# Rescheduling the pool engine's norm and dispatch work, and spreading the end-of-loop routing work of the last units over the pool, scalar, vector and tensor queues

A Trainium2 kernel in raw Bass, reviewed for correctness before it was run.

## The reference

~~~python
import numpy as np
import jax
import jax.numpy as jnp
def _softmax(x, axis=-1):
    return jax.nn.softmax(x, axis=axis)
def _gelu(x):
    return jax.nn.gelu(x, approximate=True)
def _silu(x):
    return jax.nn.silu(x)
def _sigmoid(x):
    return jax.nn.sigmoid(x)
def _layernorm(x, axis=-1, eps=1e-05):
    m = jnp.mean(x, axis=axis, keepdims=True)
    v = jnp.var(x, axis=axis, keepdims=True)
    return (x - m) / jnp.sqrt(v + eps)
def _scatter_add(tgt, idx, src, axis=0):
    return tgt.at[idx].add(src)
def _segment_sum(src, seg, n):
    return jax.ops.segment_sum(src, seg, n)
kernel_name = 'mk_xattn_ffn_d1_seqx_r8_839012'
def setup_inputs(seed: int=0):
    np.random.seed(seed)
    _w = jnp.asarray
    def _rec_inputs():
        import jax
        import jax.numpy as jnp
        _rk = jax.random.key(seed)
        x = 7.22e-05 + 1 * jax.random.normal(jax.random.fold_in(_rk, 1), (32, 128, 128), jnp.float32)
        _lenS = 128 - jax.random.randint(jax.random.fold_in(_rk, 7), (32,), 0, max(1, 128 // 4) + 1, jnp.int32)
        _lenS2 = 128 - jax.random.randint(jax.random.fold_in(_rk, 8), (32,), 0, max(1, 128 // 4) + 1, jnp.int32)
        _ctx_1024P = jax.random.normal(jax.random.fold_in(_rk, 11), (32, 16, 128), jnp.float32)
        _ctx_1024c = jax.random.dirichlet(jax.random.fold_in(_rk, 511), 0.3 * jnp.ones((16,), jnp.float32), (32, 128))
        _ctx_1024t = jnp.einsum('bsk,bkd->bsd', _ctx_1024c, _ctx_1024P)
        _ctx_1024t = _ctx_1024t * jax.lax.rsqrt(jnp.mean(jnp.square(_ctx_1024t)) + 1e-12) * 0.953939
        ctx_1024 = 4.13588e-05 + 0.999923 * (_ctx_1024t + 0.3 * jax.random.normal(jax.random.fold_in(_rk, 611), (32, 128, 128), jnp.float32))
        return (x, ctx_1024)
    x, ctx_1024 = _rec_inputs()
    def _L0_xattn_setup():
        import jax, jax.numpy as jnp
        import numpy as np
        H = 16
        def _forward(queries, keys, values, Wq, bq, Wk, bk, Wv, bv, Wo, bo):
            N, L, _ = queries.shape
            q = (queries @ Wq + bq).reshape(N, L, H, -1)
            k = (keys @ Wk + bk).reshape(N, L, H, -1)
            v = (values @ Wv + bv).reshape(N, L, H, -1)
            qp = jax.nn.elu(q) + 1.0
            kp = jax.nn.elu(k) + 1.0
            D = qp.shape[-1]
            K = v.shape[-1]
            def step(sums, inp):
                q_t, k_t, v_t = inp
                sums = sums + jnp.einsum('bhd,bhk->bhdk', k_t, v_t)
                out_t = jnp.einsum('bhdk,bhd->bhk', sums, q_t)
                return (sums, out_t)
            init = jnp.zeros((N, H, D, K), qp.dtype)
            xs = (jnp.swapaxes(qp, 0, 1), jnp.swapaxes(kp, 0, 1), jnp.swapaxes(v, 0, 1))
            _, res = jax.lax.scan(step, init, xs)
            res = jnp.swapaxes(res, 0, 1)
            Z = jnp.cumsum(qp, axis=1)
            out = (res / Z).reshape(N, L, -1)
            return out @ Wo + bo
        key = jax.random.key(seed)
        ks = jax.random.split(key, 8)
        N, L, dm = (4, 256, 128)
        scale = 0.02
        rn = lambda k, shape: jax.random.normal(k, shape, dtype=jnp.float32)
        return {'queries': rn(ks[0], (N, L, dm)), 'keys': rn(ks[1], (N, L, dm)), 'values': rn(ks[2], (N, L, dm)), 'Wq': rn(ks[3], (dm, dm)) * scale, 'bq': jnp.zeros((dm,), jnp.float32), 'Wk': rn(ks[4], (dm, dm)) * scale, 'bk': jnp.zeros((dm,), jnp.float32), 'Wv': rn(ks[5], (dm, dm)) * scale, 'bv': jnp.zeros((dm,), jnp.float32), 'Wo': rn(ks[6], (dm, dm)) * scale, 'bo': jnp.zeros((dm,), jnp.float32)}
    _L0_xattn_all = _L0_xattn_setup()
    _L0_xattn_in = {k: v for k, v in _L0_xattn_all.items() if k in ('Wq', 'bq', 'Wk', 'bk', 'Wv', 'bv', 'Wo', 'bo')}
    del _L0_xattn_all
    def _L0_ffn_setup():
        import jax, jax.numpy as jnp
        import numpy as np
        E, K = (8, 2)
        key = jax.random.key(seed)
        ks = jax.random.split(key, 5)
        B, S, H, I = (2, 128, 128, 512)
        scale_h = 1.0 / np.sqrt(H)
        scale_i = 1.0 / np.sqrt(I)
        return {'hidden_states': jax.random.normal(ks[0], (B, S, H), jnp.float32), 'conf_w': jax.random.normal(ks[1], (E, H), jnp.float32) * 0.1 * scale_h, 'conf_b': jnp.zeros((E,), jnp.float32), 'gate_w': jax.random.normal(ks[2], (E, I, H), jnp.float32) * scale_h, 'up_w': jax.random.normal(ks[3], (E, I, H), jnp.float32) * scale_h, 'down_w': jax.random.normal(ks[4], (E, H, I), jnp.float32) * scale_i, 'wealth': jnp.ones((E,), jnp.float32)}
    _L0_ffn_all = _L0_ffn_setup()
    _L0_ffn_in = {k: v for k, v in _L0_ffn_all.items() if k in ('conf_w', 'conf_b', 'gate_w', 'up_w', 'down_w', 'wealth')}
    del _L0_ffn_all
    return {'x': x, 'ctx_1024': ctx_1024, 'L0_xattn_Wq': _L0_xattn_in['Wq'], 'L0_xattn_bq': _L0_xattn_in['bq'], 'L0_xattn_Wk': _L0_xattn_in['Wk'], 'L0_xattn_bk': _L0_xattn_in['bk'], 'L0_xattn_Wv': _L0_xattn_in['Wv'], 'L0_xattn_bv': _L0_xattn_in['bv'], 'L0_xattn_Wo': _L0_xattn_in['Wo'], 'L0_xattn_bo': _L0_xattn_in['bo'], 'L0_ffn_conf_w': _L0_ffn_in['conf_w'], 'L0_ffn_conf_b': _L0_ffn_in['conf_b'], 'L0_ffn_gate_w': _L0_ffn_in['gate_w'], 'L0_ffn_up_w': _L0_ffn_in['up_w'], 'L0_ffn_down_w': _L0_ffn_in['down_w'], 'L0_ffn_wealth': _L0_ffn_in['wealth']}
def reference(x, ctx_1024, L0_xattn_Wq, L0_xattn_bq, L0_xattn_Wk, L0_xattn_bk, L0_xattn_Wv, L0_xattn_bv, L0_xattn_Wo, L0_xattn_bo, L0_ffn_conf_w, L0_ffn_conf_b, L0_ffn_gate_w, L0_ffn_up_w, L0_ffn_down_w, L0_ffn_wealth):
    import jax
    import jax.numpy as jnp
    def _L0_xattn_ref(queries, keys, values, Wq, bq, Wk, bk, Wv, bv, Wo, bo):
        import jax, jax.numpy as jnp
        import numpy as np
        H = 16
        def _forward(queries, keys, values, Wq, bq, Wk, bk, Wv, bv, Wo, bo):
            N, L, _ = queries.shape
            q = (queries @ Wq + bq).reshape(N, L, H, -1)
            k = (keys @ Wk + bk).reshape(N, L, H, -1)
            v = (values @ Wv + bv).reshape(N, L, H, -1)
            qp = jax.nn.elu(q) + 1.0
            kp = jax.nn.elu(k) + 1.0
            D = qp.shape[-1]
            K = v.shape[-1]
            def step(sums, inp):
                q_t, k_t, v_t = inp
                sums = sums + jnp.einsum('bhd,bhk->bhdk', k_t, v_t)
                out_t = jnp.einsum('bhdk,bhd->bhk', sums, q_t)
                return (sums, out_t)
            init = jnp.zeros((N, H, D, K), qp.dtype)
            xs = (jnp.swapaxes(qp, 0, 1), jnp.swapaxes(kp, 0, 1), jnp.swapaxes(v, 0, 1))
            _, res = jax.lax.scan(step, init, xs)
            res = jnp.swapaxes(res, 0, 1)
            Z = jnp.cumsum(qp, axis=1)
            out = (res / Z).reshape(N, L, -1)
            return out @ Wo + bo
        return _forward(queries, keys, values, Wq, bq, Wk, bk, Wv, bv, Wo, bo)
    def _L0_ffn_ref(hidden_states, conf_w, conf_b, gate_w, up_w, down_w, wealth):
        import jax, jax.numpy as jnp
        import numpy as np
        E, K = (8, 2)
        x = hidden_states
        confidences = jax.nn.sigmoid(jnp.einsum('bsh,eh->bse', x, conf_w) + conf_b)
        bids = confidences * wealth
        top_bids, selected_experts = jax.lax.top_k(bids, K)
        sorted_bids = -jnp.sort(-bids, axis=-1)
        payments = jnp.broadcast_to(sorted_bids[..., K:K + 1], top_bids.shape)
        routing_weights = jax.nn.softmax(top_bids, axis=-1)
        combine = jnp.sum(jax.nn.one_hot(selected_experts, E, dtype=x.dtype) * routing_weights[..., None], axis=2)
        def ffn(gw, uw, dw):
            g = jnp.einsum('bsh,ih->bsi', x, gw)
            u = jnp.einsum('bsh,ih->bsi', x, uw)
            return jnp.einsum('bsi,hi->bsh', jax.nn.silu(g) * u, dw)
        expert_out = jax.vmap(ffn)(gate_w, up_w, down_w)
        output = jnp.einsum('ebsh,bse->bsh', expert_out, combine)
        return output
    x = x + _L0_xattn_ref(_layernorm(x, axis=-1), ctx_1024, ctx_1024, L0_xattn_Wq, L0_xattn_bq, L0_xattn_Wk, L0_xattn_bk, L0_xattn_Wv, L0_xattn_bv, L0_xattn_Wo, L0_xattn_bo)
    x = x + _L0_ffn_ref(_layernorm(x, axis=-1), L0_ffn_conf_w, L0_ffn_conf_b, L0_ffn_gate_w, L0_ffn_up_w, L0_ffn_down_w, L0_ffn_wealth)
    return x
_drawn_inputs = setup_inputs
def setup_inputs(seed=0):
    import zlib
    import numpy as np
    out = dict(_drawn_inputs(seed))
    spreads = {'L0_xattn_bq': (0.0, 0.1),
     'L0_xattn_bk': (0.0, 0.608),
     'L0_xattn_bv': (0.0, 0.1),
     'L0_xattn_bo': (0.0, 0.1),
     'L0_ffn_conf_b': (0.0, 0.1),
     'L0_ffn_wealth': (1.0, 0.2)}
    factors = {'L0_xattn_Wk': 3.177}
    for name, (base, spread) in spreads.items():
        noise = np.random.default_rng([zlib.crc32(name.encode()), seed]).standard_normal(out[name].shape)
        drawn = base * np.exp(spread * noise) if base else spread * noise
        out[name] = jnp.asarray(drawn.astype(out[name].dtype))
    for name, factor in factors.items():
        out[name] = (out[name] * factor).astype(out[name].dtype)
    return out
~~~

## The kernel before

This version passed the check below.

Parts that the change does not touch are left out, as marked.

~~~python
import math
from contextlib import ExitStack
import concourse.bass as bass
from concourse import mybir
ALU = mybir.AluOpType
ACT = mybir.ActivationFunctionType
AX_X = mybir.AxisListType.X
F32 = mybir.dt.float32
F16 = mybir.dt.float16
BF16 = mybir.dt.bfloat16
U32 = mybir.dt.uint32
I32 = mybir.dt.int32
P = 128
WSCALE = 64.0
EPS = 1e-5
SEED_SCALE = -math.log(2.0) / 2 ** 23
LOWEST = -3.0e38
SEED_BIAS = -129.0 * math.log(2.0) - 0.0299
def attention_moe_kernel(nc, x_tok, ctx_t, qk_pack, vo_pack, bias_pack, w_pack, out_tok):
    L, NB, D = x_tok.shape
    E, _, I3 = w_pack.shape
    I = I3 // 3
    H, HD = 16, D // 16
    UB = 4
    UNITS = NB // UB
    UT = UB * L
    CH = 64
    NCH = UB * L // CH
    RG = 4
    RJ = 2 * RG
    SPAN = L + CH
    IC = I // P
    HC = IC // 2
    TOP = 2
    NT = NB * L
    TB = 2
    TT = TB * P
    REGION = NT + TT
    ROW = D + 2
    BLOCKS = (NT * TOP + E * (P - 1)) // P
    SINGLES = E + 1
    PAIRS = -(-(BLOCKS - SINGLES) // TB)
    TILES = PAIRS + SINGLES
    FULL_UNITS = UNITS - 2
    FULL = (FULL_UNITS * UT * TOP - E * (TT - 1)) // TT
    LATER = TILES - FULL
    LATER_PAIRS = PAIRS - FULL
    LAST_PAIRS = 7
    LAST_SINGLES = 2
    FIRST_PAIRS = PAIRS - LAST_PAIRS
    FIRST_SINGLES = SINGLES - LAST_SINGLES
    LAST = FIRST_PAIRS + FIRST_SINGLES
    LASTS = LAST_PAIRS + LAST_SINGLES
    GROUPS = ((LAST, 4), (TILES - LAST_SINGLES - 3, 6), (TILES - LAST_SINGLES - 1, 7))
    SEGS = 2 * E
    FAR = 4.0 * NT
    assert L == P and D == P and E == UNITS and HD == 8 and L == 2 * CH
    with ExitStack() as ctx:
        def sb(name, shape, dt=F32):
            return ctx.enter_context(nc.sbuf_tensor(name, shape, dt))
        def sem(name):
            return ctx.enter_context(nc.semaphore(name))
# ... lines 63 to 74 left out
        QK = 2 * P
        BIAS = QK + P + E
# ... lines 77 to 103 left out
        Z = sb("Z", [P, UT])
# ... lines 105 to 181 left out
        W = 3 * IC * P
        COLS = 2 * W
        w_both = sb("w_both", [P, E, 2, W], F16)
        w_flat = w_both[:].rearrange("p e h w -> p (e h w)")
        METAS = 8
# ... lines 187 to 217 left out
        BACK = UB * TOP * P
# ... lines 219 to 225 left out
        by_expert = nc.dram_tensor("by_expert", (E * REGION + TT, ROW), F32, kind="Internal").ap()
        by_expert_halves = by_expert.bitcast(F16)
        by_token = nc.dram_tensor("by_token", (NT * TOP, D), F32, kind="Internal").ap()
        low_banks = [ctx.enter_context(nc.psum_tensor(f"bank{i}", [P, 512], F32)) for i in range(2)]
        scores4 = ctx.enter_context(nc.psum_tensor("scores4", [P, RG, 512], F32))
        high_banks = [ctx.enter_context(nc.psum_tensor(f"bank{i}", [P, 512], F32)) for i in range(6, 8)]
# ... lines 232 to 333 left out
        FULL_TABLE = 11
        LAST_TABLE = 10
        TABLE = 23
        ROWS_AT = 20
        ROUTER = 8
        N_BIAS = 10
        PLAIN = 2
        N_EARLY = 13
        N_ZERO = 16
        N_IDENT = 17
        N_MADE = 37
        def units(body, last_body):
            for u in range(UNITS - 1):
                body(u, u % 2)
            last_body(UNITS - 1, (UNITS - 1) % 2)
        DVE_OUTS = [2, 3, 4, 5, 6]
        HALVES = [slice(UNITS * UB - UB, UNITS * UB - UB // 2), slice(UNITS * UB - UB // 2, UNITS * UB)]
# ... lines 351 to 381 left out
        def first(u):
            return isinstance(u, int) and u == 0
        def last(u):
            return isinstance(u, int) and u == UNITS - 1
        @block.sync
        def _(sp):
# ... lines 388 to 428 left out
            AT_ONCE = 8
# ... lines 430 to 456 left out
            SINGLES_AT = [FULL - 2 + 2 * j for j in range(SINGLES)]
# ... lines 458 to 498 left out
        def _(pool):
# ... lines 500 to 504 left out
            def rstd(mv_done, mv, ve, nm, ve_done, rs, rs_done, shift, shift_done, u):
                pool.wait_ge(mv_done, UB * (u + 1))
                pool.tensor_tensor(nm[:], zero[:], mv[:, :, 0], ALU.subtract).then_inc(ve_done, 1)
                pool.tensor_tensor(ve[:], mv[:, :, 1], eps[:], ALU.add).then_inc(ve_done, 1)
                pool.wait_ge(ve_done, 2 * u + 2)
                pool.tensor_tensor(rs[:], ve[:], minus_half[:], ALU.pow).then_inc(rs_done, 1)
                pool.wait_ge(rs_done, u + 1)
                pool.tensor_tensor(shift[:], nm[:], rs[:], ALU.mult).then_inc(shift_done, 1)
            def front(u):
                if u >= 1:
                    pool.wait_ge(xhat_done, UB * u)
                rstd(mv1_done, mv1, ve1, nm1, ve1_done, rstd1, rstd1_done, shift1, shift1_done, u)
            def tail(u):
                rstd(mv2_done, mv2, ve2, nm2, ve2_done, rstd2, rstd2_done, shift2, shift2_done, u)
            def tail_rows(u, par):
                pool.wait_ge(row_hi_done, u + 1)
                for s in range(TOP):
                    pool.tensor_tensor(row_halves[par][:, :, s, D:2 * D], x2hat[par][:], row_halves[par][:, :, s, 0:D], ALU.subtract).then_inc(row_lo_done, 1)
                if not first(u):
                    pool.wait_ge(id_next, u)
                pool.tensor_tensor(row_ids[par][:, :, :, D + 1], pair_id[:], unit_start[:], ALU.add).then_inc(row_id_done, 1)
            def dispatch(u, batches):
                if 0 in batches:
                    rows_ready(u)
                for b in batches:
                    for s in range(TOP):
                        scatter(u, b, s)
            def scatter(u, b, s):
                pool.indirect_dma_start(by_expert, bass.IndirectOffsetOnAxis(ap=rows_to[u % 2][:, s, b:b + 1], axis=0),
                                        token_rows[u % 2][:, b, s, :], None).then_inc(dispatched[u % 2], 16)
            def rows_ready(u):
                pool.wait_ge(row_lo_done, TOP * (u + 1))
                pool.wait_ge(weights_done, TOP * (u + 1))
                pool.wait_ge(rows_to_done, u + 1)
                pool.wait_ge(row_id_done, u + 1)
                pool.tensor_tensor(unit_start[:], unit_start[:], unit_ids[:], ALU.add).then_inc(id_next, 1)
            def body(u, par):
                if not last(u):
                    front(u + 1)
                if u >= 2:
                    tail_rows(u - 2, par)
                if last(u):
                    dispatch(u - 2, [0])
                if not first(u):
                    tail(u - 1)
                if u == UNITS - 2:
                    dispatch(u - 2, range(UB))
                elif u >= 2 and not last(u):
                    rows_ready(u - 2)
                    scatter(u - 2, 0, 0)
                    pool.wait_ge(off_done, UB * u + 3)
                    scatter(u - 2, 0, 1)
                    pool.wait_ge(x2T_copied, u)
                    scatter(u - 2, 1, 0)
                    pool.wait_ge(qk_done, 2 * (u + 2))
                    scatter(u - 2, 1, 1)
                    pool.wait_ge(lg_tanh, u)
                    scatter(u - 2, 2, 0)
                    pool.wait_ge(top_done, UB * u)
                    scatter(u - 2, 2, 1)
                    pool.wait_ge(off_done, UB * u + 4)
                    scatter(u - 2, 3, 0)
                    pool.wait_ge(av_done, UB * u + 4)
                    scatter(u - 2, 3, 1)
                elif u >= 2:
                    dispatch(u - 2, [1, 2, 3])
            made(pool.memset(ones[:], 1.0))
            made(pool.affine_select(ident[:], ones[:], [[1, P]], ALU.is_equal, 0.0, base=0, channel_multiplier=-1))
            made(pool.memset(minus_half[:], -0.5))
            made(pool.memset(eps[:], EPS))
            made(pool.memset(seed_bias[:], SEED_BIAS))
            made(pool.memset(half_one[:], 0.5))
            made(pool.memset(half_scale[:], 0.5 / WSCALE))
            made(pool.memset(zero[:], 0.0))
            made(pool.memset(forbid[:], 0.0))
# ... lines 580 to 584 left out
            made(pool.affine_select(headsel[:], headsel[:], [[4 * HD, RG], [HD, 4]], ALU.is_ge, 0.0, base=HD - 1, channel_multiplier=-1))
            front(0)
            made(pool.iota(iota8[:], [[1, E]], base=0, channel_multiplier=0, allow_small_or_imprecise_dtypes=True))
            made(pool.memset(ones_b[:], 1.0))
# ... lines 589 to 616 left out
            def biases():
# ... lines 618 to 627 left out
                part(pool.tensor_copy(bias_rows[0:1, :], bias_part[0][0:1, :]))
                part(pool.tensor_tensor(bias_rest, bias_given, bias_part[0], ALU.subtract))
                part(pool.tensor_copy(bias_part[1], bias_rest))
                part(pool.tensor_copy(bias_rows[32:33, :], bias_part[1][32:33, :]))
                part(pool.tensor_tensor(bias_rest, bias_rest, bias_part[1], ALU.subtract))
                part(pool.tensor_copy(bias_part[0], bias_rest))
                part(pool.tensor_copy(bias_rows[64:65, :], bias_part[0][64:65, :]))
                assert n[0] == N_BIAS, n[0]
            counts()
            body(0, 0)
            biases()
            for u in range(1, UNITS):
                body(u, u % 2)
            tail_rows(UNITS - 2, (UNITS - 2) % 2)
            dispatch(UNITS - 2, range(UB - 1))
            tail(UNITS - 1)
            dispatch(UNITS - 2, range(UB - 1, UB))
            def tile_step(i, k):
                pool.wait_ge(y_done, blocks(i + 1))
                for s in range(size(i)):
                    number = row_number[:, i % METAS, s, 1:2] if i < LAST else last_number[:, i - LAST, s, 1:2]
                    pool.indirect_dma_start(by_token, bass.IndirectOffsetOnAxis(ap=number, axis=0),
                                            y_sb[:, k, s, :], None, bounds_check=NT * TOP - 1,
                                            oob_is_err=False).then_inc(y_stored[k], 16)
                if i == 2:
                    tail_rows(UNITS - 1, (UNITS - 1) % 2)
                if 5 <= i < 5 + UB:
                    dispatch(UNITS - 1, [i - 5])
            tiles(pool, tile_step)
        @block.scalar
        def _(act):
            def weights(u, par, m):
                act.wait_ge(w_loaded[par][m], 16 * (u // 2) + 16)
                act.activation(w_both[:, u, 0, m * I:(m + 1) * I], w_raw[par][:, m, :], ACT.Copy, scale=WSCALE).then_inc(whi_done, 1)
            def norm(dst, u, rs, shift, done):
                for b in range(UB):
                    act.activation(dst[:, b, :], x_all[:, bass.ds(u * UB + b, 1), :].rearrange("p o d -> p (o d)"),
                                   ACT.Identity, bias=shift[:, b:b + 1], scale=rs[:, b:b + 1]).then_inc(done, 1)
            def front_norm(u):
                act.wait_ge(shift1_done, u + 1)
                if not first(u):
                    act.wait_ge(xT_ps, u)
                norm(xhat, u, rstd1, shift1, xhat_done)
            def tail_norm(u, par):
                act.wait_ge(shift2_done, u + 1)
                if u >= 2:
                    act.wait_ge(row_lo_done, TOP * (u - 1))
                norm(x2hat[par], u, rstd2, shift2, x2hat_done)
            def front_copy_x(u):
                act.wait_ge(xT_ps, u + 1)
                act.activation(xT[:], bank[0][:], ACT.Copy).then_inc(xT_copied, 1)
            def front_neg(u, m):
                ps, ready, bneg = ((bank[1], k_ps, bk_neg), (bank[0], q_ps, bq_neg))[m]
                act.wait_ge(ready, u + 1)
                act.activation(expn[:, m, :], ps[:], ACT.Relu, bias=bneg[:], scale=-1.0).then_inc(neg_done, 1)
            def front_exp(u, m):
                if u < PLAIN:
                    act.wait_ge(neg_done, 2 * u + m + 1)
                    act.activation(expn[:, m, :], expn[:, m, :], ACT.Exp, scale=-1.0).then_inc(exp_done, 1)
                else:
                    if u == PLAIN:
                        act.wait_ge(const_made, N_MADE)
# ... lines 690 to 716 left out
            def tail_x2(u, par):
                act.wait_ge(x2T_ps, u + 1)
                act.activation(x2T[:], tail_bank(u), ACT.Copy).then_inc(x2T_copied, 1)
            def tail_rows(u, par):
                act.wait_ge(x2hat_done, UB * (u + 1))
                if u >= 2:
                    act.wait_ge(dispatched[par], 16 * UB * TOP * (u // 2))
                act.activation(row_halves[par][:, :, :, 0:D], x2hat[par][:].unsqueeze(2).to_broadcast([P, UB, TOP, D]), ACT.Copy).then_inc(row_hi_done, 1)
            def tail_tanh1(u):
                act.wait_ge(lg_ps, u + 1)
                act.activation(conf_t[:], tail_bank(u)[:, 0:UB * E].rearrange("p (b e) -> p b e", b=UB), ACT.Tanh, scale=0.5).then_inc(lg_tanh, 1)
            def tail_tanh2(u):
                act.wait_ge(vdiff_done, u + 1)
                if not first(u):
                    act.wait_ge(weights_done, TOP * u)
                act.activation(vtanh[:], vdiff[:], ACT.Tanh, scale=0.5).then_inc(vtanh_done, 1)
            def tail_weights(u, par):
                act.wait_ge(vtanh_done, u + 1)
                for s, sign in enumerate((-1.0, 1.0)):
                    act.activation(token_rows[par][:, :, s, D], vtanh[:], ACT.Identity, bias=half_scale[:],
                                   scale=sign * 0.5 / WSCALE).then_inc(weights_done, 1)
            def body(u, par):
                if first(u):
                    off_scores(u, 0)
                for m in range(3):
                    weights(u, par, m)
                if not first(u):
                    off_scores(u, 0)
                if u + 1 < PLAIN:
# ... lines 746 to 750 left out
                front_copy_x(u + 1)
                if not first(u):
                    tail_norm(u - 1, 1 - par)
                off_scores(u, 2)
                if u + 1 < PLAIN:
                    front_neg(u + 1, 1)
                if not first(u):
                    tail_x2(u - 1, 1 - par)
                front_exp(u + 1, 1)
                z_seed(u)
                if not first(u):
                    tail_tanh1(u - 1)
                front_keys(u + 1, 1 - par, range(2, 4))
                off_scores(u, 3)
                z_series(u)
                if not first(u):
                    tail_tanh2(u - 1)
                    tail_rows(u - 1, 1 - par)
                    tail_weights(u - 1, 1 - par)
            def last_body(u, par):
                off_scores(u, 0)
                for m in range(3):
                    weights(u, par, m)
                off_scores(u, 1)
                z_seed(u)
                off_scores(u, 2)
                tail_norm(u - 1, 1 - par)
                off_scores(u, 3)
                tail_x2(u - 1, 1 - par)
                z_series(u)
                tail_tanh1(u - 1)
                tail_rows(u - 1, 1 - par)
                tail_tanh2(u - 1)
                tail_weights(u - 1, 1 - par)
            act.wait_ge(const_made, 1)
            act.activation(exp_warm[:], ones[:, 0:1], ACT.Exp)
            front_norm(0)
            act.wait_ge(const_dve, 5)
            front_neg(0, 0)
            front_copy_x(0)
            front_exp(0, 0)
            front_neg(0, 1)
            front_exp(0, 1)
            front_keys(0, 0, range(1))
            units(body, last_body)
            def results(i, kk):
                act.wait_ge(y_ps, i + 1)
                if i < LAST:
                    act.wait_ge(meta_loaded[i % METAS], 16 * (i // METAS) + 16)
                else:
                    act.wait_ge(last_loaded[i - LAST], 32)
                if at_least(i, 4):
                    act.wait_ge(y_stored[kk], stored_before(i))
                for s in range(size(i)):
                    act.activation(y_sb[:, kk, s, :], bank[6 + kk % 2][:, s * P:(s + 1) * P], ACT.Copy,
                                   scale=meta_of(i)[:, s, 0:1]).then_inc(y_done, 1)
            def silu_of(i, q):
# ... lines 808 to 813 left out
            def high(i, k, q):
# ... lines 815 to 817 left out
                slot = half_slot(i, q)
                act.activation(hid_hi[:, k % 2, slot, :], hid[:, slot, :], ACT.Copy).then_inc(hi_done, 1)
            def tile_step(i, k):
                if before_end(i):
# ... lines 822 to 844 left out
            def copy_out(u):
                act.wait_ge(sum_ps, u + 1)
                act.activation(x_all[:, u * UB:(u + 1) * UB, :].rearrange("p b d -> p (b d)"), bank[u], ACT.Copy).then_inc(act_out_done, 1)
                act.wait_ge(act_out_done, u + 1)
                store(u)
# ... lines 850 to 861 left out
        def _(dve):
# ... lines 863 to 906 left out
            def front_z(u, par):
                if not first(u):
                    dve.wait_ge(o_done, u)
                for b in range(UB):
                    cols = slice(b * L, (b + 1) * L)
                    dve.tensor_tensor_scan(Z[:, cols], ones[:], qT[par][:, cols], 0.0, ALU.mult, ALU.subtract).then_inc(z_done, 1)
            def front_zerr(u):
                dve.wait_ge(zseed_done, u + 1)
# ... lines 915 to 921 left out
            def mask_scores(u, b):
                dve.wait_ge(scores_ps, UB * u + b + 1)
                if b >= 2 or not first(u):
                    dve.wait_ge(av_done, UB * u + b - 1)
                dve.tensor_scalar(Pm_banks[b % 2][:, 0:2, :], scores4[:, 0:2, 0:2 * SPAN], 0.0, None, ALU.max).then_inc(diag_done, 1)
            def tail_o(u, par):
                dve.wait_ge(av_done, UB * (u + 1))
                dve.wait_ge(rz_done, u + 1)
# ... lines 930 to 934 left out
            def tail_bids(u):
# ... lines 936 to 944 left out
                dve.wait_ge(top_done, UB * (u + 1))
                dve.tensor_tensor(vdiff[:], top[:, :, 1], top[:, :, 0], ALU.subtract).then_inc(vdiff_done, 1)
            def tail_choose(u):
                step = [ROUTER * u + 1]
# ... lines 949 to 958 left out
                done(dve.tensor_tensor(chosen[:], hot[:, 0], hot[:, 1], ALU.add))
            def tail_place(u):
                dve.wait_ge(rank_ps, u + 1)
                for g, (_, under) in enumerate(GROUPS):
# ... lines 963 to 966 left out
                dve.tensor_reduce(chosen_sum[:], chosen[:].rearrange("p b e -> p e b"), AX_X, ALU.add).then_inc(placing, 1)
                dve.wait_ge(placing, 3 * u + 2)
                dve.tensor_tensor(place[:], hot[:], rank[:].unsqueeze(1).to_broadcast([P, TOP, UB, E]), ALU.mult).then_inc(placing, 1)
                dve.tensor_tensor(before[:], before[:], chosen_sum[:], ALU.add).then_inc(before_done, 1)
                dve.wait_ge(placing, 3 * u + 3)
                if u >= 2:
                    dve.wait_ge(dispatched[u % 2], 16 * UB * TOP * (u // 2))
                with nc.allow_low_precision(reason="a row's number is a whole number, exact in any of the types"):
                    dve.tensor_reduce(rows_to[u % 2][:], place[:], AX_X, ALU.add).then_inc(rows_to_done, 1)
            def weights(u, par, m):
                dve.wait_ge(whi_done, 3 * u + m + 1)
                cols = slice(m * I, (m + 1) * I)
                dve.scalar_tensor_tensor(w_both[:, u, 1, cols], w_raw[par][:, m, :], WSCALE, w_both[:, u, 0, cols], ALU.mult, ALU.subtract).then_inc(wlo_done, 1)
            n_full = [0]
            def full_entry(ins):
                ins.then_inc(full_table, 1)
                n_full[0] += 1
                dve.wait_ge(full_table, n_full[0])
            row_bits = P.bit_length() - 1
# ... lines 986 to 1008 left out
            def table_taken():
                entry(dve.tensor_scalar(taken_to[:, 1:1 + E], full_to[:], float(TB * FULL), None, ALU.min))
                entry(dve.tensor_tensor(taken[:], taken_to[:, 1:1 + E], taken_to[:, 0:E], ALU.subtract))
                entry(dve.scalar_tensor_tensor(seg_base[:, 0:E], taken[:], float(P), seg_base[:, 0:E], ALU.mult, ALU.add))
            def table_segments():
# ... lines 1014 to 1018 left out
                entry(dve.tensor_copy(seg[:], seg_u[:]))
                entry(dve.tensor_tensor(seg[:, 0:E], seg[:, 0:E], taken[:], ALU.subtract))
            def table_steps():
                entry(dve.tensor_tensor_scan(seg_to[:], ones[0:1, 0:SEGS], seg[:], 0.0, ALU.mult, ALU.add))
                entry(dve.scalar_tensor_tensor(seg_base[:, E:SEGS], seg[:, 0:E], float(P), seg_base[:, 0:E], ALU.mult, ALU.add))
                entry(dve.tensor_tensor(seg_step[:], seg_base[:, 1:SEGS + 1], seg_base[:, 0:SEGS], ALU.subtract))
                entry(dve.scalar_tensor_tensor(seg_step[:], seg[:], float(-P), seg_step[:], ALU.mult, ALU.add))
                entry(dve.tensor_scalar(single_from[:], seg_to[:, E - 1:E], float(TB * LATER_PAIRS), None, ALU.min))
# ... lines 1027 to 1045 left out
            N = len(GROUPS)
# ... lines 1047 to 1055 left out
            def last_waits():
# ... lines 1057 to 1062 left out
                assert n_last[0] == LAST_TABLE, n_last[0]
            def body(u, par):
                if first(u):
                    mask_scores(u, 0)
                    front_v(0, 0)
                else:
                    tail_o(u - 1, 1 - par)
                front_v(u + 1, 1 - par)
                if not first(u):
                    mask_scores(u, 0)
                    tail_x1(u - 1)
# ... lines 1074 to 1086 left out
                front_zerr(u)
                if not first(u):
                    tail_bids(u - 1)
                    tail_choose(u - 1)
                mask_scores(u, 3)
                front_rz(u)
                if not first(u):
                    tail_place(u - 1)
            def last_body(u, par):
                tail_o(u - 1, 1 - par)
                mask_scores(u, 0)
                tail_x1(u - 1)
                tail_stats(u - 1)
                tail_aggregate(u - 1)
                mask_scores(u, 1)
                front_z(u, par)
                full_segments()
                mask_scores(u, 2)
                front_zerr(u)
                mask_scores(u, 3)
                full_tiles()
                for m in range(3):
                    weights(u, par, m)
                front_rz(u)
                tail_bids(u - 1)
                tail_choose(u - 1)
                tail_place(u - 1)
            def first_keys(js):
                dve.wait_ge(qk_done, 1)
                for j in js:
                    dve.tensor_scalar(Kexp[0][:, :, j, :], kT[:].rearrange("p (c s) -> p c s", s=CH), headmask[:, j:j + 1], None,
                                      ALU.mult).then_inc(kexp_done, 1)
            dve.memset(Vexp[0][:], 0.0)
            front_stats(0, 0)
            front_aggregate(0)
            dve.wait_ge(qk_loaded, 16)
# ... lines 1123 to 1130 left out
            first_keys(range(1, 4))
            elu_q(0, 0)
            dve.wait_ge(shift1_done, 1)
            front_stats(1, 1)
            front_aggregate(1)
            dve.wait_ge(const_loaded, 16)
            dve.tensor_scalar(wealth_half[:], wealth_b, 0.5, None, ALU.mult).then_inc(const_dve, 1)
            dve.wait_ge(const_made, N_MADE)
            units(body, last_body)
            tail_o(UNITS - 1, (UNITS - 1) % 2)
            def hidden(i, k, q):
                step, slot = blocks(i) + q, half_slot(i, q)
                dve.wait_ge(silu_done, step + 1)
                dve.wait_ge(up_ps, step + 1)
                if at_least(i, 1):
                    dve.wait_ge(lo_done, step - 1)
                dve.scalar_tensor_tensor(hid[:, slot, :], bank[2 + slot], 1.0 / WSCALE, silu[:, slot, :],
                                         ALU.mult, ALU.mult).then_inc(hid_done, 1)
            def low(i, k, q):
                slot = half_slot(i, q)
                dve.wait_ge(hi_done, blocks(i) + q + 1)
                dve.tensor_tensor(hid_lo[:, k % 2, slot, :], hid[:, slot, :], hid_hi[:, k % 2, slot, :], ALU.subtract).then_inc(lo_done, 1)
            def tile_step(i, k):
                hidden(i, k, 0)
                if size(i) == TB:
                    hidden(i, k, 1)
                if i == 0:
                    tail_x1(UNITS - 1)
                for q in range(size(i)):
                    low(i, k, q)
                    if i == 4 and q == 0:
                        tail_bids(UNITS - 1)
                if i == 0:
                    tail_stats(UNITS - 1)
                    tail_aggregate(UNITS - 1)
                if i == 1:
                    table_taken()
                if i == 4:
                    tail_choose(UNITS - 1)
                if i == 6:
                    tail_place(UNITS - 1)
                if i == 8:
                    table_segments()
# ... lines 1174 to 1209 left out
        def _(pe):
# ... lines 1211 to 1243 left out
            def scores(u, par, b):
                if b >= 1 or not first(u):
                    pe.wait_ge(diag_done, UB * u + b)
                    pe.wait_ge(off_done, UB * u + b)
# ... lines 1248 to 1253 left out
                for j in range(2):
                    for h in range(2):
                        c = 2 * b + h
                        at, n = (0, L) if h == 0 else (L, CH)
                        for r in range(RG):
                            rows = slice(32 * r, 32 * r + 32)
# ... lines 1260 to 1262 left out
            def values(u, par, b):
                if b == 0:
                    pe.wait_ge(vexp_done, 2 * (u + 1))
                    if not first(u):
                        pe.wait_ge(o_done, u)
                pe.wait_ge(diag_done, UB * u + b + 1)
                pe.wait_ge(off_done, UB * u + b + 1)
                for h in range(2):
                    c = 2 * b + h
                    at, n = (0, L) if h == 0 else (L, CH)
                    for j in range(2):
                        for r in range(RG):
                            ins = pe.matmul(bank[6][32 * r:32 * r + 32, c * CH:c * CH + n], Vexp[par][:, c, 2 * r:2 * r + 2, :].rearrange("p g k -> p (g k)")[:, 16 * j:16 * j + 32],
                                            Pm[:, b % 2, 2 * r + j, at:at + n],
                                            start=(b == 0 and h == 0 and j == 0), stop=(h == 1 and j == 1), skip_group_check=True)
                ins.then_inc(av_done, 1)
            def full_count():
                pe.wait_ge(before_done, FULL_UNITS)
                pe.matmul(bank[0][:, 0:E], ones_b[:], before[:], start=True, stop=True).then_inc(full_ps, 1)
            def tail_out(u):
                if not first(u):
                    pe.wait_ge(rows_to_done, u)
                if first(u):
                    pe.wait_ge(bias_made, N_BIAS)
                pe.matmul(tail_bank(u).rearrange("p (b d) -> p b d", b=UB), ones_b[:], bias_rows[:, QK:QK + P].unsqueeze(1).to_broadcast([P, UB, P]),
                          start=True, stop=False, skip_group_check=True)
                pe.wait_ge(o_done, u + 1)
                for b in range(UB):
                    ins = pe.matmul(tail_bank(u)[:, b * P:(b + 1) * P], oT[:, b * L:(b + 1) * L], Wo_s, start=False, stop=True, skip_group_check=True)
                ins.then_inc(ao_ps, 1)
            def tail_x2(u, par):
                pe.wait_ge(x2hat_done, UB * (u + 1))
                for b in range(UB):
                    ins = pe.transpose(tail_bank(u)[:, b * L:(b + 1) * L], x2hat[par][:, b, :], ident[:])
                ins.then_inc(x2T_ps, 1)
            def tail_logits(u):
# ... lines 1299 to 1303 left out
                ins.then_inc(lg_ps, 1)
            def tail_rank(u):
                pe.wait_ge(router, ROUTER * u + ROUTER)
                if not first(u):
                    pe.wait_ge(before_done, u)
                ps = tail_bank(u)[:, 64:64 + UB * E]
# ... lines 1310 to 1315 left out
                pe.matmul(ps.rearrange("p (b e) -> p b e", b=UB), ones_b[:], before[:].unsqueeze(1).to_broadcast([P, UB, E]),
                          start=False, stop=True, skip_group_check=True).then_inc(rank_ps, 1)
            def zeros(n, begin, into=6):
                for _ in range(n):
                    pe.matmul(bank[into].rearrange("p (b t) -> p b t", b=UB), zero_b[:], ones_b[:].unsqueeze(1).to_broadcast([P, UB, P]),
                              start=begin, stop=True, skip_group_check=True)
            def body(u, par):
                if not first(u):
                    tail_out(u - 1)
                front_project_k(u + 1, 1 - par)
# ... lines 1326 to 1331 left out
                front_project_q(u + 1)
                if not first(u):
                    tail_x2(u - 1, 1 - par)
                values(u, par, 1)
                if not first(u):
                    tail_logits(u - 1)
                scores(u, par, 3)
                if u < UNITS - 2:
                    front_values(u + 2, par)
                values(u, par, 2)
                if not first(u):
                    tail_rank(u - 1)
                values(u, par, 3)
                scores(u + 1, 1 - par, 0)
            def last_body(u, par):
                full_count()
                tail_out(u - 1)
                zeros(4, True)
                scores(u, par, 1)
                values(u, par, 0)
                zeros(3, False)
                scores(u, par, 2)
                values(u, par, 1)
                scores(u, par, 3)
                zeros(6, False)
                tail_x2(u - 1, 1 - par)
                values(u, par, 2)
                values(u, par, 3)
                tail_logits(u - 1)
                zeros(12, True, into=5)
                tail_rank(u - 1)
                zeros(6, True, into=5)
            pe.wait_ge(const_made, 2)
            for _ in range(8):
                pe.matmul(bank[5][:, 0:P], ident[:], ident[:], start=True, stop=True)
            pe.wait_ge(qk_loaded, 16)
            front_project_k(0, 0)
            pe.wait_ge(const_loaded, 16)
            front_values(0, 0)
            front_transpose_x(0)
            front_project_q(0)
            pe.wait_ge(const_made, N_ZERO)
            zeros(11, True, into=5)
            pe.wait_ge(const_made, N_IDENT)
            scores(0, 0, 0)
            pe.wait_ge(const_dve, 5)
            pe.wait_ge(const_made, N_MADE)
            units(body, last_body)
            def all_count():
                pe.wait_ge(before_done, UNITS)
# ... lines 1382 to 1387 left out
            def gate_up(i, k, col):
# ... lines 1389 to 1392 left out
                if i < LAST:
                    pe.wait_ge(xgT_loaded[k], 16 * (i // 4) + 16)
                    x_hi, x_lo = xgT[:, k, 0, 0:n], xgT[:, k, 1, 0:n]
                else:
                    pe.wait_ge(last_loaded[i - LAST], 32)
                    x_hi, x_lo = last_xgT[i - LAST][:, 0, 0:n], last_xgT[i - LAST][:, 1, 0:n]
# ... lines 1399 to 1410 left out
            def down(i, k, col):
# ... lines 1412 to 1417 left out
                for q in range(size(i)):
# ... lines 1419 to 1421 left out
                    for c in chunks:
                        high, low = weights_of(i, col, 2 * I + c * P)
                        for s in range(size(i)):
                            ps = bank[6 + k % 2][:, s * P:(s + 1) * P]
                            h = slice((c % per) * n + s * P, (c % per) * n + (s + 1) * P)
                            pe.matmul(ps, hid_hi[:, k % 2, slot, h], high, start=(c == 0 and s == 0), stop=False, skip_group_check=True)
                            pe.matmul(ps, hid_hi[:, k % 2, slot, h], low, start=False, stop=False, skip_group_check=True)
                    pe.wait_ge(lo_done, blocks(i) + q + 1)
# ... lines 1430 to 1441 left out
            def tile_steps(i, n, cols, following):
                for j in range(n):
                    k = (i + j) % 4
                    gate_up(i + j, k, cols[1 + j])
                    if j == n - 1 and following:
                        if i + n == FULL:
                            pe.wait_ge(table, TABLE)
                        more = load_cols(i + n, following)
                    if i + j == 0:
                        tail_out(UNITS - 1)
                    if i + j == 6:
                        tail_rank(UNITS - 1)
                    if at_least(i + j, 1):
                        down(i + j - 1, (k - 1) % 4, cols[j])
                    if i + j == 2:
                        tail_x2(UNITS - 1, (UNITS - 1) % 2)
                    if i + j == 3:
                        tail_logits(UNITS - 1)
                    if i + j == 7:
                        all_count()
                return more if following else None
            TURN = 8
            assert FULL % TURN == 0 and TILES % TURN == 0
            pe.wait_ge(wlo_done, 3 * E)
            pe.wait_ge(full_table, FULL_TABLE)
            held_cols = load_cols(0, TURN)
            for i in range(0, TILES, TURN):
                held_cols = tile_steps(i, TURN, held_cols, TURN if i + TURN < TILES else 0)
            down(TILES - 1, (TILES - 1) % 4, None)
            pe.wait_ge(silu_done, blocks(TILES))
# ... lines 1472 to 1478 left out
def kernel(**inputs):
# ... lines 1480 to 1504 left out
    for name, a in layout.items():
        a = _np.ascontiguousarray(a)
        arrays[f"in_{name}_dram"] = a
        args.append(nc.dram_tensor(f"in_{name}_dram", a.shape, _mybir.dt.from_np(a.dtype), kind="ExternalInput").ap())
    args.append(nc.dram_tensor("out_dram", (length, n, width), _mybir.dt.float32, kind="ExternalOutput").ap())
# ... lines 1510 to 1513 left out
~~~

## The change

The change shortens the critical path around the last units of the attention loop. The pool engine computes the first norm's scale and shift one unit earlier, between scatters, so the scalar engine never waits for them. For the last units, the low halves of the token rows are shared out: pool and scalar split unit 5, and the vector engine does unit 6. The rank and placement of unit 6 move into the first expert tile, and `tail_o` of the last unit moves ahead of the router work, so that the tensor engine starts the experts sooner.

~~~diff
--- before.py
+++ after.py
@@ -519,38 +519,42 @@
             def tail_rows(u, par):
                 pool.wait_ge(row_hi_done, u + 1)
                 for s in range(TOP):
                     pool.tensor_tensor(row_halves[par][:, :, s, D:2 * D], x2hat[par][:], row_halves[par][:, :, s, 0:D], ALU.subtract).then_inc(row_lo_done, 1)
+                tail_ids(u, par)
+            def first_low(u, par):
+                pool.wait_ge(row_hi_done, u + 1)
+                pool.tensor_tensor(row_halves[par][:, :, 0, D:2 * D], x2hat[par][:], row_halves[par][:, :, 0, 0:D], ALU.subtract).then_inc(row_lo_done, 1)
+            def tail_ids(u, par):
                 if not first(u):
                     pool.wait_ge(id_next, u)
                 pool.tensor_tensor(row_ids[par][:, :, :, D + 1], pair_id[:], unit_start[:], ALU.add).then_inc(row_id_done, 1)
             def dispatch(u, batches):
                 if 0 in batches:
+                    pool.wait_ge(row_lo_done, TOP * (u + 1))
                     rows_ready(u)
                 for b in batches:
                     for s in range(TOP):
                         scatter(u, b, s)
             def scatter(u, b, s):
                 pool.indirect_dma_start(by_expert, bass.IndirectOffsetOnAxis(ap=rows_to[u % 2][:, s, b:b + 1], axis=0),
                                         token_rows[u % 2][:, b, s, :], None).then_inc(dispatched[u % 2], 16)
             def rows_ready(u):
-                pool.wait_ge(row_lo_done, TOP * (u + 1))
                 pool.wait_ge(weights_done, TOP * (u + 1))
                 pool.wait_ge(rows_to_done, u + 1)
                 pool.wait_ge(row_id_done, u + 1)
                 pool.tensor_tensor(unit_start[:], unit_start[:], unit_ids[:], ALU.add).then_inc(id_next, 1)
             def body(u, par):
-                if not last(u):
-                    front(u + 1)
                 if u >= 2:
                     tail_rows(u - 2, par)
-                if last(u):
-                    dispatch(u - 2, [0])
                 if not first(u):
                     tail(u - 1)
                 if u == UNITS - 2:
-                    dispatch(u - 2, range(UB))
-                elif u >= 2 and not last(u):
+                    dispatch(u - 2, range(2))
+                    front(u + 1)
+                    dispatch(u - 2, range(2, UB))
+                elif u >= 2:
+                    pool.wait_ge(row_lo_done, TOP * (u - 1))
                     rows_ready(u - 2)
                     scatter(u - 2, 0, 0)
                     pool.wait_ge(off_done, UB * u + 3)
                     scatter(u - 2, 0, 1)
@@ -561,14 +565,27 @@
                     pool.wait_ge(lg_tanh, u)
                     scatter(u - 2, 2, 0)
                     pool.wait_ge(top_done, UB * u)
                     scatter(u - 2, 2, 1)
+                    front(u + 2)
                     pool.wait_ge(off_done, UB * u + 4)
                     scatter(u - 2, 3, 0)
                     pool.wait_ge(av_done, UB * u + 4)
                     scatter(u - 2, 3, 1)
-                elif u >= 2:
-                    dispatch(u - 2, [1, 2, 3])
+                else:
+                    front(u + 2)
+            def last_body(u, par):
+                first_low(u - 2, par)
+                tail_ids(u - 2, par)
+                rows_ready(u - 2)
+                scatter(u - 2, 0, 0)
+                scatter(u - 2, 1, 0)
+                tail(u - 1)
+                for b in range(2, UB):
+                    scatter(u - 2, b, 0)
+                pool.wait_ge(row_lo_done, TOP * (u - 1))
+                for b in range(UB):
+                    scatter(u - 2, b, 1)
             made(pool.memset(ones[:], 1.0))
             made(pool.affine_select(ident[:], ones[:], [[1, P]], ALU.is_equal, 0.0, base=0, channel_multiplier=-1))
             made(pool.memset(minus_half[:], -0.5))
             made(pool.memset(eps[:], EPS))
@@ -633,13 +650,14 @@
                 part(pool.tensor_copy(bias_part[0], bias_rest))
                 part(pool.tensor_copy(bias_rows[64:65, :], bias_part[0][64:65, :]))
                 assert n[0] == N_BIAS, n[0]
             counts()
-            body(0, 0)
+            front(1)
             biases()
-            for u in range(1, UNITS):
+            for u in range(UNITS - 1):
                 body(u, u % 2)
-            tail_rows(UNITS - 2, (UNITS - 2) % 2)
+            last_body(UNITS - 1, (UNITS - 1) % 2)
+            tail_ids(UNITS - 2, (UNITS - 2) % 2)
             dispatch(UNITS - 2, range(UB - 1))
             tail(UNITS - 1)
             dispatch(UNITS - 2, range(UB - 1, UB))
             def tile_step(i, k):
@@ -766,21 +784,25 @@
                 if not first(u):
                     tail_tanh2(u - 1)
                     tail_rows(u - 1, 1 - par)
                     tail_weights(u - 1, 1 - par)
+            def second_low(u, par):
+                act.wait_ge(row_lo_done, TOP * u + 1)
+                act.activation(row_halves[par][:, :, 1, D:2 * D], row_halves[par][:, :, 0, D:2 * D], ACT.Copy).then_inc(row_lo_done, 1)
             def last_body(u, par):
                 off_scores(u, 0)
+                second_low(u - 2, par)
                 for m in range(3):
                     weights(u, par, m)
                 off_scores(u, 1)
                 z_seed(u)
                 off_scores(u, 2)
                 tail_norm(u - 1, 1 - par)
                 off_scores(u, 3)
+                tail_rows(u - 1, 1 - par)
                 tail_x2(u - 1, 1 - par)
                 z_series(u)
                 tail_tanh1(u - 1)
-                tail_rows(u - 1, 1 - par)
                 tail_tanh2(u - 1)
                 tail_weights(u - 1, 1 - par)
             act.wait_ge(const_made, 1)
             act.activation(exp_warm[:], ones[:, 0:1], ACT.Exp)
@@ -972,8 +994,11 @@
                 if u >= 2:
                     dve.wait_ge(dispatched[u % 2], 16 * UB * TOP * (u // 2))
                 with nc.allow_low_precision(reason="a row's number is a whole number, exact in any of the types"):
                     dve.tensor_reduce(rows_to[u % 2][:], place[:], AX_X, ALU.add).then_inc(rows_to_done, 1)
+            def tail_low(u, par, s):
+                dve.wait_ge(row_hi_done, u + 1)
+                dve.tensor_tensor(row_halves[par][:, :, s, D:2 * D], x2hat[par][:], row_halves[par][:, :, s, 0:D], ALU.subtract).then_inc(row_lo_done, 1)
             def weights(u, par, m):
                 dve.wait_ge(whi_done, 3 * u + m + 1)
                 cols = slice(m * I, (m + 1) * I)
                 dve.scalar_tensor_tensor(w_both[:, u, 1, cols], w_raw[par][:, m, :], WSCALE, w_both[:, u, 0, cols], ALU.mult, ALU.subtract).then_inc(wlo_done, 1)
@@ -1106,12 +1131,14 @@
                 mask_scores(u, 3)
                 full_tiles()
                 for m in range(3):
                     weights(u, par, m)
+                for s in range(TOP):
+                    tail_low(u - 1, 1 - par, s)
                 front_rz(u)
+                tail_o(u, par)
                 tail_bids(u - 1)
                 tail_choose(u - 1)
-                tail_place(u - 1)
             def first_keys(js):
                 dve.wait_ge(qk_done, 1)
                 for j in js:
                     dve.tensor_scalar(Kexp[0][:, :, j, :], kT[:].rearrange("p (c s) -> p c s", s=CH), headmask[:, j:j + 1], None,
@@ -1136,9 +1163,8 @@
             dve.wait_ge(const_loaded, 16)
             dve.tensor_scalar(wealth_half[:], wealth_b, 0.5, None, ALU.mult).then_inc(const_dve, 1)
             dve.wait_ge(const_made, N_MADE)
             units(body, last_body)
-            tail_o(UNITS - 1, (UNITS - 1) % 2)
             def hidden(i, k, q):
                 step, slot = blocks(i) + q, half_slot(i, q)
                 dve.wait_ge(silu_done, step + 1)
                 dve.wait_ge(up_ps, step + 1)
@@ -1154,8 +1180,9 @@
                 hidden(i, k, 0)
                 if size(i) == TB:
                     hidden(i, k, 1)
                 if i == 0:
+                    tail_place(UNITS - 2)
                     tail_x1(UNITS - 1)
                 for q in range(size(i)):
                     low(i, k, q)
                     if i == 4 and q == 0:
@@ -1279,9 +1306,9 @@
             def full_count():
                 pe.wait_ge(before_done, FULL_UNITS)
                 pe.matmul(bank[0][:, 0:E], ones_b[:], before[:], start=True, stop=True).then_inc(full_ps, 1)
             def tail_out(u):
-                if not first(u):
+                if not first(u) and not last(u):
                     pe.wait_ge(rows_to_done, u)
                 if first(u):
                     pe.wait_ge(bias_made, N_BIAS)
                 pe.matmul(tail_bank(u).rearrange("p (b d) -> p b d", b=UB), ones_b[:], bias_rows[:, QK:QK + P].unsqueeze(1).to_broadcast([P, UB, P]),
@@ -1358,10 +1385,8 @@
                 values(u, par, 2)
                 values(u, par, 3)
                 tail_logits(u - 1)
                 zeros(12, True, into=5)
-                tail_rank(u - 1)
-                zeros(6, True, into=5)
             pe.wait_ge(const_made, 2)
             for _ in range(8):
                 pe.matmul(bank[5][:, 0:P], ident[:], ident[:], start=True, stop=True)
             pe.wait_ge(qk_loaded, 16)
@@ -1447,8 +1472,9 @@
                         if i + n == FULL:
                             pe.wait_ge(table, TABLE)
                         more = load_cols(i + n, following)
                     if i + j == 0:
+                        tail_rank(UNITS - 2)
                         tail_out(UNITS - 1)
                     if i + j == 6:
                         tail_rank(UNITS - 1)
                     if at_least(i + j, 1):
~~~

## The check

The check is the build for the chip, then a run in the instruction-level simulator with its race detector on. The run must end, and the outputs must be finite and agree with the reference within bounds. The ways it can end:

A. it passes
B. a data race: two accesses to the same memory (SBUF, PSUM or DRAM) that nothing orders, a PSUM bank conflict among them
C. a semaphore race: a wait that different increments can meet, or an increment or clear that is not ordered with a wait and can change what the wait sees
D. deadlock or hang: instructions wait on each other for ever, whether the build finds the cycle, the simulator stops, or the run times out
E. NaN or inf turns up in an output or on the way
F. wrong values: finite, but they differ from the reference by more than the check allows
G. a read of memory that was never written or still holds another tile's data, or an access out of bounds
H. the build refuses the kernel: no space, an operand or instruction that the hardware rules do not allow, or a check of the builder such as low-precision accumulation
I. the chip stops the program with an error

## The review, before the run

Sizes: UNITS = 8, UB = 4, TOP = 2. Pool runs `front(0)`, `front(1)`, `body(0..6)`, `last_body(7)`, then `tail_ids(6)` and `dispatch(6, …)`.

**1. Calls of `front`.** The `else` branch gives `front(u + 2)` for u = 0, 1, which is units 2 and 3. The `elif u >= 2` branch gives `front(u + 2)` for u = 2..5, which is units 4..7. The `u == UNITS - 2` branch then calls `front(u + 1)` at u = 6, which is unit 7 again.

None of the second call's waits hold it back. `xhat_done >= 28` is met by unit 6's norm, and `mv1_done >= 32` was already met. `ve1_done >= 16` was met by the first call, so `pow` may read `ve1` before this call's write is known to be complete. `rstd1_done >= 8` is stale in the same way before `shift1` is formed. The Trainium skill's GPSIMD Engine Reference says consecutive Pool instructions are no barrier between the cores.

The cross-engine case is worse. ACT's `front_norm(7)` passes on `shift1_done >= 8` from the first call, then reads `rstd1` and `shift1` for four activations. Those belong to ACT's `body(6)`, beside Pool's `body(6)`. Before its second `front(7)`, Pool waits for `row_hi_done >= 5`, `mv2_done >= 24`, `row_lo_done >= 10`, `weights_done >= 10` and `rows_to_done >= 5`. None of these follows the norm of unit 7; that would take `xhat_done >= 32`. So Pool rewrites `rstd1` and `shift1` unordered with ACT's reads. The values are the same, but the accesses still race.

**2. `tail_ids(6)`.** It writes word D+1 of every row of `token_rows[0]`. Unit 4's scatters read those rows, and they complete at `dispatched[0] = 384`. The old `tail_rows(6)` waited for `row_hi_done >= 7`, which ACT raises only after waiting for `dispatched[0] >= 384`. The new call waits only for `id_next >= 6`, which is Pool's own increment in `rows_ready(5)`.

Pool's waits in `last_body` reach `row_hi_done >= 6`, `rows_to_done >= 6`, `mv2_done >= 28` and `row_lo_done >= 12`. The unit 5 chain waits on `dispatched[1] >= 256`, the other parity. Issuing a DMA earlier does not finish it: the skill's DMA: Bandwidth & Descriptors takes only the full semaphore count as completion. This is a second race, between a DMA read and a Pool write.

**3. `row_lo_done` with three writers.** Pool makes it 11, and ACT waits for 11 and makes it 12. DVE makes 13 and 14 after `row_hi_done >= 7`, which ACT raises after `second_low`. Pool waits for 14 before unit 7's increments. This is ordered.

**4. Split rows of unit 5.** `first_low` waits for `row_hi_done >= 6`. The s = 0 scatters follow Pool's wait on `row_id_done`, and the s = 1 scatters wait for 12. ACT only reads the s = 0 half beside the scatters. Safe.

**5. `x2hat` reuse.** `tail_norm(7)` waits for `row_lo_done >= 12`, and `second_low` does not read `x2hat`. `tail(7)` follows `row_lo_done >= 14`, which implies unit 6's norm is done. Safe.

**6. Moved rank and placement.** `tail_rank(6)` needs `router >= 56` and `before_done >= 6`, both from earlier DVE work. `tail_place(6)` precedes `hidden(1)` on DVE, so `down(1)`, the first later user of bank 7, comes after the rank read. Dropping the `rows_to_done` wait in `tail_out(7)` relies on `tail_bank(7)` being a different bank from `tail_bank(6)`; the definition is left out, but the tile phase's use of banks 6 and 7 supports it.

**7. Deadlock.** `front(u + 2)` needs ACT's norm of u + 1 and DVE's aggregate of u + 2. The visible start of DVE's queue already does unit 1 before the loop, which fits aggregating u + 2 in `body(u)`. `second_low`, `tail_low` and `tail_o(7)` wait only on earlier work. No cycle was found.

**8. Numerics.** Copying the s = 0 low half to s = 1 gives the same value as the subtraction it replaces. Nothing new can overflow.

Least trust: the `u == UNITS - 2` branch with its second `front(7)`, and next the bare `tail_ids(UNITS - 2, …)`.

Chances: A 5%, B 84%, C 5%, D 3%, E 0.5%, F 1%, G 0.5%, H 0.5%, I 0.5%.

Forecast: B

## The result

The version failed with a data race.

~~~text
RaceCondition: Single-core race (core 0)
READ(ve1) without proper synchronization with prior op WRITE(ve1) which is Pool instruction #190, but this READ is only synchronized with Pool instructions through #182.
Prior Instruction I-1580 :  PL TensorTensor out=[dt.float32@ve1_set:[[4, 128], [1, 4]]] in=[dt.float32@mv1_set+1:[[8, 128], [2, 4]], dt.float32@eps_set:[[4, 128], [1, 4]]] op=AluOpType.add  update:S[ve1_done]++1
Current Instruction I-1582 :  PL TensorTensor wait:S[ve1_done]>=16 out=[dt.float32@rstd1_set:[[4, 128], [1, 4]]] in=[dt.float32@ve1_set:[[4, 128], [1, 4]], dt.float32@minus_half_set:[[4, 128], [1, 4]]] op=AluOpType.pow  update:S[rstd1_done]++1
~~~

## The repair

A later version passed the same check. Against the failing version:

~~~diff
--- before.py
+++ after.py
@@ -543,21 +543,19 @@
                 pool.wait_ge(rows_to_done, u + 1)
                 pool.wait_ge(row_id_done, u + 1)
                 pool.tensor_tensor(unit_start[:], unit_start[:], unit_ids[:], ALU.add).then_inc(id_next, 1)
             def body(u, par):
                 if u >= 2:
                     tail_rows(u - 2, par)
                 if not first(u):
                     tail(u - 1)
                 if u == UNITS - 2:
-                    dispatch(u - 2, range(2))
-                    front(u + 1)
-                    dispatch(u - 2, range(2, UB))
+                    dispatch(u - 2, range(UB))
                 elif u >= 2:
                     pool.wait_ge(row_lo_done, TOP * (u - 1))
                     rows_ready(u - 2)
                     scatter(u - 2, 0, 0)
                     pool.wait_ge(off_done, UB * u + 3)
                     scatter(u - 2, 0, 1)
                     pool.wait_ge(x2T_copied, u)
                     scatter(u - 2, 1, 0)
                     pool.wait_ge(qk_done, 2 * (u + 2))
@@ -650,18 +648,19 @@
                 part(pool.tensor_copy(bias_part[0], bias_rest))
                 part(pool.tensor_copy(bias_rows[64:65, :], bias_part[0][64:65, :]))
                 assert n[0] == N_BIAS, n[0]
             counts()
             front(1)
             biases()
             for u in range(UNITS - 1):
                 body(u, u % 2)
             last_body(UNITS - 1, (UNITS - 1) % 2)
+            pool.wait_ge(row_hi_done, UNITS - 1)
             tail_ids(UNITS - 2, (UNITS - 2) % 2)
             dispatch(UNITS - 2, range(UB - 1))
             tail(UNITS - 1)
             dispatch(UNITS - 2, range(UB - 1, UB))
             def tile_step(i, k):
                 pool.wait_ge(y_done, blocks(i + 1))
                 for s in range(size(i)):
                     number = row_number[:, i % METAS, s, 1:2] if i < LAST else last_number[:, i - LAST, s, 1:2]
                     pool.indirect_dma_start(by_token, bass.IndirectOffsetOnAxis(ap=number, axis=0),
~~~

## Which parts matter

Each of these was run through the same check:

- only the part of the repair at lines 552 to 554 (from `dispatch(u - 2, range(2))`) of the failing version: failed with a data race ("RaceCondition: Single-core race (core 0) / WRITE(token_rows0) without proper synchronization with prior op READ(token_rows0) that updates dispatched0 to 272, but this WRITE only waited on dispatched0 >= 256. The prior op is SDMA packets on SWDGE queue 0 (qPoolDynamic) engines 0,1,2,3,4,5,6,7,8,9,10,11,12,13,14,15 (#32 on engine 0). / Prior Instruction I-1567 :  PL DMACopy out=[dt.float32@by_expert_set:[[130, 35072], [1, 130]]] in=[dt.float32@token_rows0_set:[[1040, 128], [1, 130]], dt.uint32@rows_to0_set:[[8, 128], [1, 1]], R[Pool_last_index_1565]] queue")
- only the part of the repair at lines 659 to 659 (from `tail_ids(UNITS - 2, (UNITS - 2) % 2)`) of the failing version: failed with a data race, as before

## Why

**The first race.** Pool calls `front` for unit 7 twice. In `body(5)` the branch `elif u >= 2:` runs `front(u + 2)`, which is `front(7)`. In `body(6)` the branch `if u == UNITS - 2:` runs `front(u + 1)`, which is `front(7)` again.

Each `front` raises `ve1_done` by 2. The calls for units 0 to 7 bring it to 16, and the last of them is the one in `body(5)`. The second `front(7)` writes `nm1` and `ve1` again and then executes `pool.wait_ge(ve_done, 2 * u + 2)`, which is a wait for 16. The first call already met that value, so the wait says nothing about the new write. The `pow` then reads `ve1`, which is the pair in the message: a write by the `ALU.add` and a read that carries `wait:S[ve1_done]>=16`.

The two Pool numbers in the message fit a count. The last Pool instruction that Pool waited for before this point is the `pow` of `tail(5)`, through `pool.wait_ge(rs_done, u + 1)`. After it come the `shift2` multiply, the `unit_start` add, the four scatters of `dispatch(u - 2, range(2))`, the `nm1` subtract and the `ve1` add. That is eight instructions, from #182 to #190, if waits and whatever sets the scatters' registers are not numbered.

**The second race.** After `last_body`, Pool runs `tail_ids(UNITS - 2, (UNITS - 2) % 2)`. It writes word D+1 of each row of `token_rows[0]`. The scatters of unit 4 read those rows.

Each even unit adds 8 × 16 = 128 to `dispatched[0]`: 128 after unit 0, 256 after unit 2, 384 after unit 4. The old `tail_rows(6)` began with `pool.wait_ge(row_hi_done, u + 1)`. ACT raises that count to 7 only after `act.wait_ge(dispatched[par], 16 * UB * TOP * (u // 2))`, which is 384. The new call drops this wait and keeps only `id_next`, which Pool raises itself. The highest count of `dispatched[0]` that reaches Pool by way of other engines is 256. The run of the first part alone shows this: a read that updates `dispatched0` to 272, the first scatter of unit 4, and a write that `only waited on dispatched0 >= 256`.

**The repair.** Deleting the second `front(u + 1)` and restoring `dispatch(u - 2, range(UB))` removes the first race. This is a cure: the call recomputed results that already existed, and unit 7's values still come from `body(5)`.

Adding `pool.wait_ge(row_hi_done, UNITS - 1)` before `tail_ids` waits for 7, and so for `dispatched[0]` at 384. This is a cure as well, because it orders the write after every read of the earlier rows.

Both parts are needed. The first alone fails on `token_rows0`, and the second alone fails with a data race "as before". The repair touches nothing else, and the repaired version passes. The ACT copy of the low half, the DVE `tail_low`, and the moved rank and placement work stay as they were.

**Not settled.** The same double call also rewrites `nm1`, `rstd1` and `shift1`, and ACT's `front_norm(7)` may read the last two at that time. No message shows that pair. The full failing version printed only the `ve1` race, so its later races were not listed.

## On a chip

The `token_rows0` race can do harm on a chip: a scatter of unit 4 that is still in flight may carry unit 6's row numbers into `by_expert`, and the Trainium skill's DMA: Bandwidth & Descriptors accepts only the full semaphore count as proof that a DMA is done. The `ve1` race looks harmless in value, since by the code the second `front(7)` recomputes the same numbers from the same `mv1`, and the stale read that the skill's GPSIMD Engine Reference describes concerns partitions written by a different core, while here both instructions cover the same partitions. No chip run is shown for either race.

## The review in hindsight

The forecast was right, and both causes were named in the order in which the runs show them. The step that decided it was to enumerate the trips of `front`: `elif u >= 2` gives units 4 to 7 and `u == UNITS - 2` gives unit 7 again. Comparing the absolute wait `ve1_done >= 16` with the count left by the first call then gave the exact pair in the message. The second race was found by asking which wait had carried `dispatched[0] >= 384` before the change; the run of the first part alone confirms it with 256 against 272.

One flaw is real but small. The review supported the `ve1` race with the rule that consecutive Pool instructions are no barrier between the cores. That rule concerns partitions written by a different core, whereas here the add and the `pow` cover the same partitions. The stale semaphore count alone carries the point. The review also ranked the ACT reads of `rstd1` and `shift1` as worse; no run shows that pair.

## What to carry to other kernels

When waits compare against absolute counts computed from a trip number, calling the same step twice with the same number leaves the second call with waits that the first call already met, as long as no count is lowered in between, so they say nothing about the second call's own writes. After moving a call between branches, list which trip each branch produces and check that each appears once. When a helper is split and only its tail is called, find what its dropped wait guaranteed through other engines, such as the completion of DMAs that still read the buffer, and compare the semaphore value needed with the value actually waited for.
